# A change to a kernel

A Trainium2 kernel in Tile for eight cores. Each change is traced through the code before it is run; then its result is given, and at the end why.

## The inputs

From the reference program:

~~~python
kernel_name = 'mk_decoder_preln_d1_seqx_r8_d85b9a'
~~~

The reference program's inputs, by name, type and shape, before any split over the cores:

~~~text
x: bfloat16 [16, 56, 128]
ctx_1024: bfloat16 [16, 1500, 128]
fside_BxS2_0: bfloat16 [16, 1500]
L0_attn_qkv_w: bfloat16 [384, 128]
L0_attn_qkv_b: bfloat16 [384]
L0_attn_proj_w: bfloat16 [128, 128]
L0_attn_proj_b: bfloat16 [128]
L0_xattn_Wq: bfloat16 [128, 128]
L0_xattn_Wk: bfloat16 [128, 128]
L0_xattn_Wv: bfloat16 [128, 128]
L0_xattn_Wo: bfloat16 [128, 128]
L0_ffn_Wg: bfloat16 [128, 32]
L0_ffn_W1: bfloat16 [32, 128, 64]
L0_ffn_W2: bfloat16 [32, 64, 128]
L0_ffn_W3: bfloat16 [32, 128, 64]
L0_ffn_Ws1: bfloat16 [128, 128]
L0_ffn_Ws2: bfloat16 [128, 128]
L0_ffn_Ws3: bfloat16 [128, 128]
~~~

## The kernel

This version passes the check below. Lines that stand in the diff are not repeated here, as marked.

~~~python
import math
from concourse import mybir
import concourse.bass as bass
F32 = mybir.dt.float32
BF = mybir.dt.bfloat16
I32 = mybir.dt.int32
ACT = mybir.ActivationFunctionType
ALU = mybir.AluOpType
AX = mybir.AxisListType
NB, S, D, H, HD = 2, 56, 128, 16, 8
SK, KC, NCH = 1500, 125, 12
NE, HE, NP = 32, 64, 17
T = NB * S
SCALE = 1.0 / math.sqrt(HD)
EPS = 1e-5
def input_shard_spec():
    ax = ("core_a", "core_b", "hbm")
    return {
        "x": (ax, None, None),
        "ctx_1024": (ax, None, None),
        "fside_BxS2_0": (ax, None),
    }
def kernel(tc, ins, outs):
    nc = tc.nc
    out = outs[0]
    with (
        tc.sbuf_pool(name="const", bufs=1) as cp,
        tc.sbuf_pool(name="work", bufs=1) as wp,
# ... lines 29 to 108 stand in the diff
        nc.vector.bn_aggr(mv[:], st[:])
        rs1 = wp.tile([T, 1], F32, name="rs1")
        nc.scalar.activation(rs1[:], mv[:, 1:2], ACT.Ln, bias=epsT[0:T])
# ... lines 112 to 121 stand in the diff
        wT = cp.tile([128, 3, D], BF, name="wT")
        wtP = ps_sc()
# ... lines 124 to 149 stand in the diff
            for r in range(2):
                nc.tensor.matmul(sP[64 * b:64 * b + 64, r, 0:448], lhsT=kT[64 * r:64 * r + 64, 64 * b:64 * b + 64],
# ... lines 152 to 221 stand in the diff
            vP = ps_ms()
            nc.tensor.matmul(vP[:, 0:n], lhsT=onesD[:], rhs=sq[:], start=True, stop=True)
            rs = wp.tile([128, n], F32, name="rs" + tag)
            nc.scalar.activation(rs[:], vP[:, 0:n], ACT.Ln, bias=epsT[:])
            nc.scalar.activation(rs[:], rs[:], ACT.Exp, scale=-0.5)
            return rs
# ... lines 228 to 326 stand in the diff
~~~

## The check

Each version is built for the chip and then run in the instruction-level simulator with its race detector on. The run must end, and the outputs must be finite and agree with the reference within bounds. A version can fail by a data race, a semaphore race, a deadlock, NaN or inf, wrong values, a read of memory that it has not written, or a refusal by the build. The simulator fills memory that was never written with NaN and refuses most reads of bytes that still belong to an earlier tile. Tile gives a tile its slot at its first write; tiles of one tag take their slots in the order in which the code first writes them, while other ready work may be reordered; a deadlock over slots is found when the kernel is built. The race detector takes semaphore waits and drains, with what follows from them, as order. Queue order serves between TensorE's matmuls and transposes, except in the row-tile case below; on another engine it does not order a compute instruction's write after an earlier compute instruction's read, whatever the distance. It also counts as data races, when nothing orders them, two engines on one PSUM bank and 32-partition quadrant, reads included; two matmuls from different row tiles of one tiling mode into one bank and quadrant; and two Pool instructions in which different Q7 cores both read or both write the same 16 partitions, the cores being counted from each operand's start partition. A wait on an engine's compute instruction covers its earlier compute instructions. Most reads of SBUF or PSUM bytes last written under another tensor's name are refused, padding included.

## Change 1, to the kernel above

~~~diff
--- before.py
+++ after.py
@@ -29,80 +29,52 @@
         tc.sbuf_pool(name="rot", bufs=4) as rp,
         tc.psum_pool(name="ps", bufs=2) as pp,
     ):
-        def ps_sc():
-            return pp.tile([128, 2, 512], F32, name="sc", tag="sc")
+        def ps_sc(dt=F32):
+            return pp.tile([128, 2, 512 if dt == F32 else 1024], dt, name="sc", tag="sc")
         def ps_ms():
             return pp.tile([128, 512], F32, name="ms", tag="ms")
         def ps_acc():
             return pp.tile([128, 512], F32, name="acc", tag="acc")
+        nc.scalar.preload_act_table_set("natural_log_exp_and_others")
         xN = cp.tile([T, D], BF, name="xN")
         nc.sync.dma_start(out=xN[:], in_=ins["x"][:, :, :].rearrange("b s d -> (b s) d"))
         qkvN = cp.tile([128, 3, D], BF, name="qkvN")
         nc.scalar.dma_start(out=qkvN[:], in_=ins["L0_attn_qkv_w"][:, :].rearrange("(c e) d -> e c d", c=3))
+        ctxN = cp.tile([KC, NB, NCH, D], BF, name="ctxN")
+        nc.sync.dma_start(out=ctxN[:, 0], in_=ins["ctx_1024"][0].rearrange("(p c) d -> p c d", c=NCH))
         qb = cp.tile([128, 1], BF, name="qb")
         bvr = cp.tile([1, D], BF, name="bvr")
         pbr = cp.tile([1, D], BF, name="pbr")
         qkvb = ins["L0_attn_qkv_b"]
+        wN = cp.tile([128, 5, D], BF, name="wN")
+        nc.sync.dma_start(out=wN[:, 1], in_=ins["L0_xattn_Wk"][:, :])
+        nc.sync.dma_start(out=wN[:, 2], in_=ins["L0_xattn_Wv"][:, :])
+        nc.sync.dma_start(out=wN[:, 0], in_=ins["L0_attn_proj_w"][:, :])
+        nc.sync.dma_start(out=wN[:, 3], in_=ins["L0_xattn_Wq"][:, :])
+        idI = cp.tile([128, 128], I32, name="idI")
+        nc.gpsimd.iota(idI[:], pattern=[[1, 128]], base=0, channel_multiplier=-1)
+        hI = cp.tile([128, 16], I32, name="hI")
+        nc.gpsimd.iota(hI[:], pattern=[[-8, 16]], base=0, channel_multiplier=1)
+        epsT = cp.tile([128, 1], F32, name="epsT")
+        nc.vector.memset(epsT[:], EPS)
+        vld = cp.tile([1, 128], BF, name="vld")
+        nc.vector.memset(vld[:], 1.0)
+        nc.vector.memset(vld[:, 56:64], 0.0)
+        nc.vector.memset(vld[:, 120:128], 0.0)
+        ones1 = cp.tile([1, T], BF, name="ones1")
+        nc.vector.memset(ones1[:], 1.0)
+        onesD = cp.tile([128, 128], BF, name="onesD")
+        nc.vector.memset(onesD[:], 1.0 / D)
+        xnT = wp.tile([128, NB, 64], BF, name="xnT")
+        nc.vector.memset(xnT[:], 0.0)
+        IC = cp.tile([128, 256], BF, name="IC")
+        ident = IC[:, 0:128]
+        nc.vector.tensor_scalar(ident, idI[:], 0.0, None, ALU.is_equal)
+        biasN = cp.tile([KC, NB, NCH], BF, name="biasN")
+        nc.gpsimd.dma_start(out=biasN[:], in_=ins["fside_BxS2_0"][:, :].rearrange("b (p c) -> p b c", c=NCH))
         nc.gpsimd.dma_start(out=qb[:], in_=qkvb[0:128].rearrange("(p o) -> p o", o=1))
         nc.gpsimd.dma_start(out=bvr[:], in_=qkvb[256:384].rearrange("(o p) -> o p", o=1))
         nc.gpsimd.dma_start(out=pbr[:], in_=ins["L0_attn_proj_b"][:].rearrange("(o p) -> o p", o=1))
-        ctxN = cp.tile([KC, NB, NCH, D], BF, name="ctxN")
-        nc.sync.dma_start(out=ctxN[:, 0], in_=ins["ctx_1024"][0].rearrange("(p c) d -> p c d", c=NCH))
-        wN = cp.tile([128, 5, D], BF, name="wN")
-        for i, (n, q) in enumerate((
-            ("L0_attn_proj_w", nc.scalar), ("L0_xattn_Wk", nc.sync), ("L0_xattn_Wv", nc.sync),
-            ("L0_xattn_Wq", nc.scalar), ("L0_xattn_Wo", nc.sync))):
-            q.dma_start(out=wN[:, i], in_=ins[n][:, :])
-        nc.sync.dma_start(out=ctxN[:, 1], in_=ins["ctx_1024"][1].rearrange("(p c) d -> p c d", c=NCH))
-        biasN = cp.tile([KC, NB, NCH], BF, name="biasN")
-        nc.gpsimd.dma_start(out=biasN[:], in_=ins["fside_BxS2_0"][:, :].rearrange("b (p c) -> p b c", c=NCH))
-        wgN = cp.tile([128, NE], BF, name="wgN")
-        nc.sync.dma_start(out=wgN[:], in_=ins["L0_ffn_Wg"][:, :])
-        w1 = cp.tile([128, NP * 128], BF, name="w1")
-        w3 = cp.tile([128, NP * 128], BF, name="w3")
-        w2 = cp.tile([128, NP, D], BF, name="w2")
-        for wt, n, ns in ((w1, "L0_ffn_W1", "L0_ffn_Ws1"), (w3, "L0_ffn_W3", "L0_ffn_Ws3")):
-            nc.sync.dma_start(out=wt[:, 0:128], in_=ins[ns][:, :])
-            nc.sync.dma_start(out=wt[:, 128:].rearrange("d (e h) -> d e h", h=HE),
-                              in_=ins[n][:, :, :].rearrange("e d h -> d e h"))
-        nc.sync.dma_start(out=w2[:, 0], in_=ins["L0_ffn_Ws2"][:, :])
-        nc.sync.dma_start(out=w2[:, 1:], in_=ins["L0_ffn_W2"][:, :, :].rearrange("(p a) h d -> (a h) p d", a=2))
-        idI = cp.tile([128, 128], I32, name="idI")
-        nc.gpsimd.iota(idI[:], pattern=[[1, 128]], base=0, channel_multiplier=-1)
-        IC = cp.tile([128, 256], BF, name="IC")
-        ident = IC[:, 0:128]
-        nc.vector.tensor_scalar(ident, idI[:], 0.0, None, ALU.is_equal)
-        nc.vector.tensor_scalar(IC[:, 128:256], ident, 1.0 / D, None, ALU.subtract)
-        hI = cp.tile([128, 16], I32, name="hI")
-        nc.gpsimd.iota(hI[:], pattern=[[-8, 16]], base=0, channel_multiplier=1)
-        m16 = cp.tile([128, 16], F32, name="m16")
-        nc.vector.tensor_scalar(m16[:], hI[:], 0.0, None, ALU.is_ge)
-        nc.vector.scalar_tensor_tensor(m16[:], hI[:], 7.0, m16[:], ALU.is_le, ALU.mult)
-        m8 = cp.tile([128, 8], F32, name="m8")
-        nc.vector.tensor_tensor(m8[:], m16[:, 0:8], m16[:, 8:16], ALU.add)
-        m4 = cp.tile([128, 4], F32, name="m4")
-        nc.vector.tensor_tensor(m4[:], m8[:, 0:4], m8[:, 4:8], ALU.add)
-        m8x = cp.tile([128, 8, T], BF, name="m8x")
-        nc.gpsimd.tensor_copy(m8x[:], m8[:].unsqueeze(2).to_broadcast([128, 8, T]))
-        onesD = cp.tile([128, 128], BF, name="onesD")
-        nc.gpsimd.memset(onesD[:], 1.0 / D)
-        vld = cp.tile([1, 128], BF, name="vld")
-        nc.gpsimd.memset(vld[:], 1.0)
-        nc.gpsimd.memset(vld[:, 56:64], 0.0)
-        nc.gpsimd.memset(vld[:, 120:128], 0.0)
-        ones1 = cp.tile([1, T], BF, name="ones1")
-        nc.gpsimd.memset(ones1[:], 1.0)
-        epsT = cp.tile([128, 1], F32, name="epsT")
-        nc.gpsimd.memset(epsT[:], EPS)
-        dmP = ps_ms()
-        nc.tensor.matmul(dmP[:, 0:32], lhsT=vld[:], rhs=ones1[:, 0:32], start=True, stop=True)
-        denM = cp.tile([128, 32], BF, name="denM")
-        nc.vector.tensor_copy(denM[:], dmP[:, 0:32])
-        pbc = cp.tile([1, D], BF, name="pbc")
-        pbs = cp.tile([1, 1], F32, name="pbs")
-        nc.vector.reduce_sum(pbs[:], pbr[:], axis=AX.X)
-        nc.vector.tensor_scalar(pbs[:], pbs[:], 1.0 / D, None, ALU.mult)
-        nc.vector.tensor_scalar(pbc[:], pbr[:], pbs[:, 0:1], None, ALU.subtract)
         st = wp.tile([T, 6], F32, name="st")
         mv = wp.tile([T, 2], F32, name="mv")
         nc.vector.bn_stats(st[:], xN[:])
@@ -112,10 +84,6 @@
         nc.scalar.activation(rs1[:], rs1[:], ACT.Exp, scale=-0.5)
         xn = wp.tile([T, D], BF, name="xn")
         nc.vector.tensor_scalar(xn[:], xN[:], mv[:, 0:1], rs1[:, 0:1], ALU.subtract, ALU.mult)
-        xcN = wp.tile([T, D], BF, name="xcN")
-        nc.vector.tensor_scalar(xcN[:], xN[:], mv[:, 0:1], None, ALU.subtract)
-        xnT = wp.tile([128, NB, 64], BF, name="xnT")
-        nc.gpsimd.memset(xnT[:], 0.0)
         xnP = ps_ms()
         nc.tensor.matmul(xnP[:, 0:T], lhsT=xn[:], rhs=ident[0:T, 0:T], start=True, stop=True)
         nc.vector.tensor_copy(xnT[:, :, 0:S], xnP[:, 0:T].rearrange("p (b s) -> p b s", b=NB))
@@ -124,26 +92,40 @@
         for i in range(3):
             nc.tensor.matmul(wtP[:, 0, i * 128:(i + 1) * 128], lhsT=qkvN[:, i], rhs=ident, start=True, stop=True)
         nc.scalar.copy(wT[:].rearrange("p c d -> p (c d)"), wtP[:, 0, 0:384])
+        m16 = cp.tile([128, 16], F32, name="m16")
+        nc.vector.tensor_scalar(m16[:], hI[:], 0.0, None, ALU.is_ge)
+        nc.vector.scalar_tensor_tensor(m16[:], hI[:], 7.0, m16[:], ALU.is_le, ALU.mult)
+        m8 = cp.tile([128, 8], F32, name="m8")
+        nc.vector.tensor_tensor(m8[:], m16[:, 0:8], m16[:, 8:16], ALU.add)
+        m4 = cp.tile([128, 4], F32, name="m4")
+        nc.vector.tensor_tensor(m4[:], m8[:, 0:4], m8[:, 4:8], ALU.add)
+        m8x = cp.tile([128, 8, S], BF, name="m8x")
+        nc.gpsimd.tensor_copy(m8x[:], m8[:].unsqueeze(2).to_broadcast([128, 8, S]))
+        dmP = ps_acc()
+        nc.tensor.matmul(dmP[:, 0:32], lhsT=vld[:], rhs=ones1[:, 0:32], start=True, stop=True)
+        denM = cp.tile([128, 32], BF, name="denM")
+        nc.vector.tensor_copy(denM[:], dmP[:, 0:32])
+        nc.vector.tensor_scalar(IC[:, 128:256], ident, 1.0 / D, None, ALU.subtract)
         qP = ps_sc()
         xf = xnT[:].rearrange("p b s -> p (b s)")
         nc.tensor.matmul(qP[:, 0, 0:128], lhsT=wT[:, 0], rhs=xf, start=True, stop=True)
-        nc.tensor.matmul(qP[:, 0, 128:256], lhsT=wT[:, 1], rhs=xf, start=True, stop=True)
-        nc.tensor.matmul(qP[:, 0, 256:384], lhsT=xf, rhs=wT[:, 2], start=True, stop=False)
-        nc.tensor.matmul(qP[:, 0, 256:384], lhsT=vld[:], rhs=bvr[:], start=False, stop=True)
+        nc.tensor.matmul(qP[:, 1, 0:128], lhsT=wT[:, 1], rhs=xf, start=True, stop=True)
+        nc.tensor.matmul(qP[:, 1, 256:384], lhsT=xf, rhs=wT[:, 2], start=True, stop=False)
+        nc.tensor.matmul(qP[:, 1, 256:384], lhsT=vld[:], rhs=bvr[:], start=False, stop=True)
         qT = wp.tile([128, T], BF, name="qT")
         kT = wp.tile([128, 128], BF, name="kT")
         vS = wp.tile([128, D], BF, name="vS")
         nc.vector.tensor_scalar(qT[:].rearrange("p (b s) -> p b s", b=NB),
                                 qP[:, 0, 0:128].rearrange("p (b s) -> p b s", b=NB)[:, :, 0:S],
                                 qb[:, 0:1], None, ALU.add)
-        nc.scalar.copy(kT[:], qP[:, 0, 128:256])
-        nc.scalar.copy(vS[:], qP[:, 0, 256:384])
+        nc.scalar.copy(kT[:], qP[:, 1, 0:128])
+        nc.scalar.copy(vS[:], qP[:, 1, 256:384])
         qbd1 = wp.tile([128, NB, 8, S], BF, name="qbd1")
         def blockdiag(dst, src):
             for b in range(NB):
                 nc.vector.tensor_tensor(
                     dst[:, b], src[:, b * S:(b + 1) * S].unsqueeze(1).to_broadcast([128, 8, S]),
-                    m8x[:, :, 0:S], ALU.mult)
+                    m8x[:], ALU.mult)
         blockdiag(qbd1, qT)
         sP = ps_sc()
         for b in range(NB):
@@ -152,70 +134,56 @@
                                  rhs=qbd1[64 * r:64 * r + 64, b].rearrange("p h s -> p (h s)"), start=True, stop=True)
         p1 = wp.tile([128, 896], BF, name="p1")
         nc.scalar.activation(p1[:].rearrange("p (r n) -> p r n", r=2), sP[:, :, 0:448], ACT.Exp, scale=SCALE)
-        def pv(acc, lhs, den, p, rows, first, last):
+        def pv_half(o, lhs, p, rows, start, stop):
             for g in range(4):
                 pr = slice(32 * g, 32 * g + 32)
-                rhs = p[rows, 224 * g:224 * g + 224]
-                nc.tensor.matmul(acc[pr, 0:224], lhsT=lhs[rows, pr], rhs=rhs, start=first, stop=last, skip_group_check=True,
-                                 tile_position=(rows.start, 32 * g))
-            for g in range(4):
-                pr = slice(32 * g, 32 * g + 32)
-                rhs = p[rows, 224 * g:224 * g + 224]
-                nc.tensor.matmul(acc[pr, 224:448], lhsT=den[rows, 0:32], rhs=rhs, start=False, stop=last, skip_group_check=True,
-                                 tile_position=(rows.start, 32 * g))
+                l = lhs[rows, pr] if lhs.shape[-1] == 128 else lhs[rows, 0:32]
+                nc.tensor.matmul(o[pr, :], lhsT=l, rhs=p[rows, 224 * g:224 * g + 224],
+                                 start=start, stop=stop, skip_group_check=True, tile_position=(rows.start, 32 * g))
+        aD, aU = ps_sc(), ps_sc()
+        for b in range(NB):
+            pv_half(aD[:, b, 0:224], denM, p1, slice(64 * b, 64 * b + 64), True, True)
+        for b in range(NB):
+            pv_half(aU[:, b, 0:224], vS, p1, slice(64 * b, 64 * b + 64), True, True)
         un1 = wp.tile([128, 4, NB, S], BF, name="un1")
-        for b in range(NB):
-            acc = ps_acc()
-            pv(acc, vS, denM, p1, slice(64 * b, 64 * b + 64), True, True)
-            r = rp.tile([128, 4, S], F32, name="rec")
-            nc.vector.reciprocal(r[:], acc[:, 224:448].rearrange("p (h s) -> p h s", h=4))
-            nc.vector.tensor_tensor(un1[:, :, b], acc[:, 0:224].rearrange("p (h s) -> p h s", h=4), r[:], ALU.mult)
+        ri = wp.tile([128, NB, 224], F32, name="ri")
+        nc.scalar.activation(ri[:], aD[:, :, 0:224], ACT.Ln)
+        nc.scalar.activation(ri[:], ri[:], ACT.Exp, scale=-1.0)
+        for b in range(NB):
+            nc.vector.tensor_tensor(un1[:, :, b], aU[:, b, 0:224].rearrange("p (h s) -> p h s", h=4),
+                                    ri[:, b].rearrange("p (h s) -> p h s", h=4), ALU.mult)
         PM = cp.tile([128, 4, 256], BF, name="PM")
         OM = cp.tile([128, 4, 256], BF, name="OM")
-        for wi, dst in ((0, PM), (4, OM)):
-            tP = ps_ms()
+        def masked_w(dst, wi):
+            tP = ps_acc()
             nc.tensor.matmul(tP[:, 0:256], lhsT=wN[:, wi], rhs=IC[:], start=True, stop=True)
+            tS = wp.tile([128, 256], BF, name="tS%d" % wi)
+            nc.vector.tensor_copy(tS[:], tP[:, 0:256])
             for h in range(4):
-                nc.scalar.mul(dst[:, h], tP[:, 0:256], m4[:, h:h + 1])
+                nc.gpsimd.tensor_scalar(dst[:, h], tS[:], m4[:, h:h + 1], 1.0, ALU.mult, ALU.mult)
+        masked_w(PM, 0)
+        pbc = cp.tile([1, D], BF, name="pbc")
+        pbs = cp.tile([1, 1], F32, name="pbs")
+        nc.vector.reduce_sum(pbs[:], pbr[:], axis=AX.X)
+        nc.vector.tensor_scalar(pbs[:], pbs[:], 1.0 / D, None, ALU.mult)
+        nc.vector.tensor_scalar(pbc[:], pbr[:], pbs[:, 0:1], None, ALU.subtract)
+        xcN = wp.tile([T, D], BF, name="xcN")
+        nc.vector.tensor_scalar(xcN[:], xN[:], mv[:, 0:1], None, ALU.subtract)
         wT2 = cp.tile([128, 3, D], BF, name="wT2")
         tP = ps_ms()
         for i in range(3):
             nc.tensor.matmul(tP[:, i * 128:(i + 1) * 128], lhsT=wN[:, 1 + i], rhs=ident, start=True, stop=True)
-        nc.scalar.copy(wT2[:].rearrange("p c d -> p (c d)"), tP[:, 0:384])
-        ctxT = cp.tile([128, NB, NCH * KC], BF, name="ctxT")
-        KT = cp.tile([128, NB, NCH * KC], BF, name="KT")
-        V = cp.tile([KC, NB, NCH, D], BF, name="V")
-        eb = cp.tile([KC, NB, NCH], F32, name="eb")
-        nc.scalar.activation(eb[:], biasN[:], ACT.Exp)
-        ebB = cp.tile([KC, NB, NCH, 32], BF, name="ebB")
-        nc.gpsimd.tensor_copy(ebB[:], eb[:].unsqueeze(3).to_broadcast([KC, NB, NCH, 32]))
-        for b in range(NB):
-            for q in range(3):
-                tb = pp.tile([128, 4, 128], BF, name="msb", tag="ms")
-                for j in range(4):
-                    c = 4 * q + j
-                    nc.tensor.transpose(tb[:, j, 0:KC], ctxN[:, b, c], ident[0:KC, 0:KC])
-                cs = slice(500 * q, 500 * q + 500)
-                nc.vector.tensor_copy(ctxT[:, b, cs].rearrange("p (j k) -> p j k", j=4), tb[:, :, 0:KC])
-                kv = ps_ms()
-                nc.tensor.matmul(kv[:, 0:500], lhsT=wT2[:, 0], rhs=ctxT[:, b, cs], start=True, stop=True)
-                nc.scalar.copy(KT[:, b, cs], kv[:, 0:500])
-                vp = ps_ms()
-                for j in range(4):
-                    c = 4 * q + j
-                    nc.tensor.matmul(vp[0:KC, 128 * j:128 * j + 128], lhsT=ctxT[:, b, c * KC:(c + 1) * KC],
-                                     rhs=wT2[:, 1], start=True, stop=True)
-                nc.vector.tensor_tensor(V[:, b, 4 * q:4 * q + 4], vp[0:KC].rearrange("p (j d) -> p j d", j=4),
-                                        eb[:, b, 4 * q:4 * q + 4].unsqueeze(2).to_broadcast([KC, 4, D]), ALU.mult)
+        nc.vector.tensor_copy(wT2[:].rearrange("p c d -> p (c d)"), tP[:, 0:384])
         xP = ps_ms()
-        for k, (src, br) in enumerate(((xN, pbr), (xcN, pbc))):
+        for k, (src, br) in enumerate(((xcN, pbc), (xN, pbr))):
             o = xP[:, k * T:(k + 1) * T]
-            nc.tensor.matmul(o, lhsT=src[:], rhs=ident[0:T, 0:T], start=True, stop=False)
-            nc.tensor.matmul(o, lhsT=br[:], rhs=ones1[:], start=False, stop=False)
+            nc.tensor.matmul(o, lhsT=src[:], rhs=ident[0:T, 0:T], start=k == 0, stop=False, skip_group_check=True)
+            nc.tensor.matmul(o, lhsT=br[:], rhs=ones1[:], start=False, stop=False, skip_group_check=True)
+        for k in range(2):
             for h in range(4):
-                nc.tensor.matmul(o, lhsT=PM[:, h, k * 128:k * 128 + 128],
-                                 rhs=un1[:, h].rearrange("p b s -> p (b s)"), start=False, stop=h == 3)
-        xc1 = xP[:, T:2 * T]
+                nc.tensor.matmul(xP[:, k * T:(k + 1) * T], lhsT=PM[:, h, 128 - k * 128:256 - k * 128],
+                                 rhs=un1[:, h].rearrange("p b s -> p (b s)"), start=False, stop=h == 3, skip_group_check=True)
+        xc1 = xP[:, 0:T]
         def rstd(xc, n, tag):
             sq = wp.tile([128, n], BF, name="sq" + tag)
             nc.scalar.activation(sq[:], xc, ACT.Square)
@@ -228,99 +196,176 @@
         xh = wp.tile([128, T], BF, name="xh")
         nc.vector.tensor_copy(xh[:], xc1)
         rs2 = rstd(xc1, T, "2")
-        xl = wp.tile([128, T], BF, name="xl")
-        nc.vector.tensor_tensor(xl[:], xc1, xh[:], ALU.subtract)
-        x1T = wp.tile([128, T], F32, name="x1T")
-        nc.vector.tensor_copy(x1T[:], xP[:, 0:T])
-        q2P = ps_ms()
+        q2P = ps_acc()
         nc.tensor.matmul(q2P[:, 0:T], lhsT=wT2[:, 2], rhs=xh[:], start=True, stop=True)
         q2 = wp.tile([128, T], BF, name="q2")
         nc.vector.tensor_tensor(q2[:], q2P[:, 0:T], rs2[:], ALU.mult)
         qbd2 = wp.tile([128, NB, 8, S], BF, name="qbd2")
         blockdiag(qbd2, q2)
-        yO = wp.tile([S, NB, D], BF, name="yO")
-        for b in range(NB):
-            acc = ps_acc()
-            for c in range(NCH):
-                sc = ps_sc()
-                for r in range(2):
-                    nc.tensor.matmul(sc[0:KC, r, 0:448], lhsT=KT[64 * r:64 * r + 64, b, c * KC:(c + 1) * KC],
-                                     rhs=qbd2[64 * r:64 * r + 64, b].rearrange("p h s -> p (h s)"), start=True, stop=True)
-                pt = rp.tile([KC, 896], BF, name="pt")
-                nc.scalar.activation(pt[:].rearrange("p (r n) -> p r n", r=2), sc[0:KC, :, 0:448], ACT.Exp, scale=SCALE)
-                pv(acc, V[:, b, c], ebB[:, b, c], pt, slice(0, KC), c == 0, c == NCH - 1)
-            r = rp.tile([128, 4, S], F32, name="rec")
-            nc.vector.reciprocal(r[:], acc[:, 224:448].rearrange("p (h s) -> p h s", h=4))
-            un = wp.tile([128, 4, S], BF, name="un%d" % b)
-            nc.vector.tensor_tensor(un[:], acc[:, 0:224].rearrange("p (h s) -> p h s", h=4), r[:], ALU.mult)
-            bs = slice(b * S, b * S + S)
-            x2P = ps_ms()
-            nc.tensor.matmul(x2P[:, S:2 * S], lhsT=ident, rhs=xh[:, bs], start=True, stop=False)
-            nc.tensor.matmul(x2P[:, S:2 * S], lhsT=ident, rhs=xl[:, bs], start=False, stop=False)
+        ctxT = cp.tile([128, NB, NCH * KC], BF, name="ctxT")
+        KT = cp.tile([128, NB, NCH * KC], BF, name="KT")
+        V = cp.tile([KC, NB, NCH, D], BF, name="V")
+        eb = cp.tile([KC, NB, NCH], F32, name="eb")
+        nc.scalar.activation(eb[:], biasN[:], ACT.Exp)
+        ebB = cp.tile([KC, NB, NCH, 32], BF, name="ebB")
+        nc.gpsimd.tensor_copy(ebB[:], eb[:].unsqueeze(3).to_broadcast([KC, NB, NCH, 32]))
+        def kv_side(b, wide):
+            for q in range(3):
+                if wide:
+                    tb = ps_sc(BF)[:, 0, 0:512].rearrange("p (j k) -> p j k", j=4)
+                else:
+                    tb = pp.tile([128, 4, 128], BF, name="msb", tag="ms")
+                for j in range(4):
+                    nc.tensor.transpose(tb[:, j, 0:KC], ctxN[:, b, 4 * q + j], ident[0:KC, 0:KC])
+                cs = slice(500 * q, 500 * q + 500)
+                nc.vector.tensor_copy(ctxT[:, b, cs].rearrange("p (j k) -> p j k", j=4), tb[:, :, 0:KC])
+                kv = ps_sc()[:, 0] if wide else ps_ms()
+                nc.tensor.matmul(kv[:, 0:500], lhsT=wT2[:, 0], rhs=ctxT[:, b, cs], start=True, stop=True)
+                (nc.scalar.copy if wide else nc.vector.tensor_copy)(KT[:, b, cs], kv[:, 0:500])
+                vp = ps_sc()[:, 0] if wide else ps_ms()
+                for j in range(4):
+                    c = 4 * q + j
+                    nc.tensor.matmul(vp[0:KC, 128 * j:128 * j + 128], lhsT=ctxT[:, b, c * KC:(c + 1) * KC],
+                                     rhs=wT2[:, 1], start=True, stop=True)
+                nc.vector.tensor_tensor(V[:, b, 4 * q:4 * q + 4], vp[0:KC].rearrange("p (j d) -> p j d", j=4),
+                                        eb[:, b, 4 * q:4 * q + 4].unsqueeze(2).to_broadcast([KC, 4, D]), ALU.mult)
+        kv_side(0, True)
+        nc.sync.dma_start(out=ctxN[:, 1], in_=ins["ctx_1024"][1].rearrange("(p c) d -> p c d", c=NCH))
+        nc.sync.dma_start(out=wN[:, 4], in_=ins["L0_xattn_Wo"][:, :])
+        wgN = cp.tile([128, NE], BF, name="wgN")
+        nc.sync.dma_start(out=wgN[:], in_=ins["L0_ffn_Wg"][:, :])
+        w1 = cp.tile([128, NP * 128], BF, name="w1")
+        w3 = cp.tile([128, NP * 128], BF, name="w3")
+        w2 = cp.tile([128, NP, D], BF, name="w2")
+        for wt, n, ns in ((w1, "L0_ffn_W1", "L0_ffn_Ws1"), (w3, "L0_ffn_W3", "L0_ffn_Ws3")):
+            nc.sync.dma_start(out=wt[:, 0:128], in_=ins[ns][:, :])
+            nc.sync.dma_start(out=wt[:, 128:].rearrange("d (e h) -> d e h", h=HE),
+                              in_=ins[n][:, :, :].rearrange("e d h -> d e h"))
+        nc.sync.dma_start(out=w2[:, 0], in_=ins["L0_ffn_Ws2"][:, :])
+        nc.sync.dma_start(out=w2[:, 1:], in_=ins["L0_ffn_W2"][:, :, :].rearrange("(p a) h d -> (a h) p d", a=2))
+        xl = wp.tile([128, T], BF, name="xl")
+        x1T = wp.tile([128, T], F32, name="x1T")
+        un = [wp.tile([128, 4, S], BF, name="un%d" % b) for b in range(NB)]
+        accs = [None, None]
+        def scores(b, c):
+            sc = ps_sc()
+            for r in range(2):
+                nc.tensor.matmul(sc[0:KC, r, 0:448], lhsT=KT[64 * r:64 * r + 64, b, c * KC:(c + 1) * KC],
+                                 rhs=qbd2[64 * r:64 * r + 64, b].rearrange("p h s -> p (h s)"), start=True, stop=True)
+            return sc
+        def expo(sc):
+            pt = rp.tile([KC, 896], BF, name="pt")
+            nc.scalar.activation(pt[:].rearrange("p (r n) -> p r n", r=2), sc[0:KC, :, 0:448], ACT.Exp, scale=SCALE)
+            return pt
+        steps = [(b, c) for b in range(NB) for c in range(NCH)]
+        scq = [scores(*steps[0]), scores(*steps[1])]
+        for i, (b, c) in enumerate(steps):
+            if c == 0:
+                accs[b] = ps_acc()
+            pt = expo(scq.pop(0))
+            if i + 2 < len(steps):
+                scq.append(scores(*steps[i + 2]))
+            pv_half(accs[b][:, 0:224], V[:, b, c], pt, slice(0, KC), c == 0, c == NCH - 1)
+            pv_half(accs[b][:, 224:448], ebB[:, b, c], pt, slice(0, KC), False, c == NCH - 1)
+            if i == 0:
+                nc.vector.tensor_tensor(xl[:], xc1, xh[:], ALU.subtract)
+                nc.vector.tensor_copy(x1T[:], xP[:, T:2 * T])
+                kv_side(1, False)
+                masked_w_late = True
+            if c == NCH - 1:
+                r = wp.tile([128, 4, S], F32, name="rec%d" % b)
+                rv = accs[b][:, 224:448].rearrange("p (h s) -> p h s", h=4)
+                if b == 0:
+                    nc.vector.reciprocal(r[:], rv)
+                else:
+                    nc.scalar.activation(r[:], rv, ACT.Ln)
+                    nc.scalar.activation(r[:], r[:], ACT.Exp, scale=-1.0)
+                nc.vector.tensor_tensor(un[b][:], accs[b][:, 0:224].rearrange("p (h s) -> p h s", h=4), r[:], ALU.mult)
+                if b == 0:
+                    tP = ps_ms()
+                    nc.tensor.matmul(tP[:, 0:256], lhsT=wN[:, 4], rhs=IC[:], start=True, stop=True)
+                    tS = wp.tile([128, 256], BF, name="tS4")
+                    nc.vector.tensor_copy(tS[:], tP[:, 0:256])
+                    for h in range(4):
+                        nc.gpsimd.tensor_scalar(OM[:, h], tS[:], m4[:, h:h + 1], 1.0, ALU.mult, ALU.mult)
+        x2P = ps_ms()
+        nc.tensor.matmul(x2P[:, 0:T], lhsT=ident, rhs=xh[:], start=True, stop=False, skip_group_check=True)
+        nc.tensor.matmul(x2P[:, 0:T], lhsT=ident, rhs=xl[:], start=False, stop=False, skip_group_check=True)
+        for b in range(NB):
             for h in range(4):
-                nc.tensor.matmul(x2P[:, S:2 * S], lhsT=OM[:, h, 128:256], rhs=un[:, h], start=False, stop=h == 3)
+                nc.tensor.matmul(x2P[:, b * S:b * S + S], lhsT=OM[:, h, 128:256], rhs=un[b][:, h], start=False, stop=h == 3,
+                                 skip_group_check=True)
+        for b in range(NB):
             for h in range(4):
-                nc.tensor.matmul(x2P[:, 0:S], lhsT=OM[:, h, 0:128], rhs=un[:, h], start=h == 0, stop=h == 3)
-            rs3 = rstd(x2P[:, S:2 * S], S, "3%d" % b)
-            xn3 = wp.tile([128, S], BF, name="xn3%d" % b)
-            nc.vector.tensor_tensor(xn3[:], x2P[:, S:2 * S], rs3[:], ALU.mult)
-            x2 = wp.tile([128, S], F32, name="x2%d" % b)
-            nc.vector.tensor_tensor(x2[:], x2P[:, 0:S], x1T[:, bs], ALU.add)
-            x2h = wp.tile([128, 2, S], BF, name="x2h%d" % b)
-            nc.gpsimd.tensor_copy(x2h[:, 0], x2[:])
-            nc.gpsimd.tensor_tensor(x2h[:, 1], x2[:], x2h[:, 0], ALU.subtract)
-            lP = ps_ms()
-            nc.tensor.matmul(lP[0:S, 0:NE], lhsT=xn3[:], rhs=wgN[:], start=True, stop=True)
-            L = wp.tile([S, NE], F32, name="L%d" % b)
-            nc.vector.tensor_copy(L[:], lP[0:S, 0:NE])
-            mx = wp.tile([S, 8], F32, name="mx%d" % b)
-            nc.vector.max(mx[:], L[:])
-            nm = wp.tile([S, 1], F32, name="nm%d" % b)
-            nc.vector.tensor_scalar(nm[:], mx[:, 0:1], -1.0, None, ALU.mult)
-            ex = wp.tile([S, NE], F32, name="ex%d" % b)
-            sm = wp.tile([S, 1], F32, name="sm%d" % b)
-            nc.scalar.activation(ex[:], L[:], ACT.Exp, bias=nm[:], accum_out=sm[:])
-            nc.vector.reciprocal(sm[:], sm[:])
-            nc.vector.scalar_tensor_tensor(ex[:], L[:], mx[:, 3:4], ex[:], ALU.is_ge, ALU.mult)
-            wt = wp.tile([S, NE], BF, name="wt%d" % b)
-            nc.vector.tensor_scalar(wt[:], ex[:], sm[:, 0:1], None, ALU.mult)
-            g = wp.tile([128, NP, S], BF, name="g%d" % b)
-            for lo, n in ((0, 9), (9, 8)):
-                w = n * S
-                h1 = ps_ms()
-                for p in range(n):
-                    nc.tensor.matmul(h1[:, p * S:p * S + S], lhsT=w1[:, (lo + p) * 128:(lo + p + 1) * 128], rhs=xn3[:],
+                nc.tensor.matmul(x2P[:, T + b * S:T + b * S + S], lhsT=OM[:, h, 0:128], rhs=un[b][:, h], start=False,
+                                 stop=h == 3, skip_group_check=True)
+        rs3 = rstd(x2P[:, 0:T], T, "3")
+        nc.scalar.preload_act_table_set("silu_and_others")
+        xn3 = wp.tile([128, T], BF, name="xn3")
+        nc.vector.tensor_tensor(xn3[:], x2P[:, 0:T], rs3[:], ALU.mult)
+        mP = ps_acc()
+        nc.tensor.matmul(mP[0:T, 0:NE], lhsT=xn3[:], rhs=wgN[:], start=True, stop=True)
+        h1s = ps_acc()
+        nc.tensor.matmul(h1s[:, 0:T], lhsT=w1[:, 0:128], rhs=xn3[:], start=True, stop=True)
+        nc.tensor.matmul(h1s[:, 128:128 + T], lhsT=w3[:, 0:128], rhs=xn3[:], start=True, stop=True)
+        L = wp.tile([T, NE], F32, name="L")
+        nc.vector.tensor_copy(L[:], mP[0:T, 0:NE])
+        mx = wp.tile([T, 8], F32, name="mx")
+        nc.vector.max(mx[:], L[:])
+        nm = wp.tile([T, 1], F32, name="nm")
+        nc.vector.tensor_scalar(nm[:], mx[:, 0:1], -0.5, None, ALU.mult)
+        th = wp.tile([T, NE], F32, name="th")
+        nc.scalar.activation(th[:], L[:], ACT.Tanh, bias=nm[:], scale=0.5)
+        e1 = wp.tile([T, NE], F32, name="e1")
+        nc.vector.tensor_scalar(e1[:], th[:], -1.0, 1.0, ALU.mult, ALU.add)
+        nc.vector.reciprocal(e1[:], e1[:])
+        sm = wp.tile([T, 1], F32, name="sm")
+        nc.vector.scalar_tensor_tensor(e1[:], th[:], 1.0, e1[:], ALU.add, ALU.mult, accum_out=sm[:])
+        nc.vector.reciprocal(sm[:], sm[:])
+        nc.vector.scalar_tensor_tensor(e1[:], L[:], mx[:, 3:4], e1[:], ALU.is_ge, ALU.mult)
+        wt = wp.tile([T, NE], BF, name="wt")
+        nc.vector.tensor_scalar(wt[:], e1[:], sm[:, 0:1], None, ALU.mult)
+        g = wp.tile([128, NP, T], BF, name="g")
+        ss = wp.tile([128, T], BF, name="ss")
+        nc.scalar.activation(ss[:], h1s[:, 0:T], ACT.Silu)
+        nc.vector.tensor_tensor(g[:, 0], ss[:], h1s[:, 128:128 + T], ALU.mult)
+        x2 = wp.tile([128, T], F32, name="x2")
+        nc.vector.tensor_tensor(x2[:], x2P[:, T:2 * T], x1T[:], ALU.add)
+        x2h = wp.tile([128, 2, T], BF, name="x2h")
+        nc.gpsimd.tensor_copy(x2h[:, 0], x2[:])
+        nc.gpsimd.tensor_tensor(x2h[:, 1], x2[:], x2h[:, 0], ALU.subtract)
+        hh = []
+        W = 4 * T
+        for q in range(4):
+            hP = ps_sc()
+            for k, w in enumerate((w1, w3)):
+                for j in range(4):
+                    p = 1 + 4 * q + j
+                    nc.tensor.matmul(hP[:, k, j * T:(j + 1) * T], lhsT=w[:, p * 128:(p + 1) * 128], rhs=xn3[:],
                                      start=True, stop=True)
-                e1 = rp.tile([128, 9 * S], F32, name="e1")
-                nc.scalar.activation(e1[:, 0:w], h1[:, 0:w], ACT.Exp, scale=-1.0)
-                s1 = rp.tile([128, 9 * S], F32, name="s1")
-                nc.vector.tensor_scalar(e1[:, 0:w], e1[:, 0:w], 1.0, None, ALU.add)
-                nc.vector.reciprocal(e1[:, 0:w], e1[:, 0:w])
-                nc.vector.tensor_tensor(s1[:, 0:w], h1[:, 0:w], e1[:, 0:w], ALU.mult)
-                h3 = ps_ms()
-                for p in range(n):
-                    nc.tensor.matmul(h3[:, p * S:p * S + S], lhsT=w3[:, (lo + p) * 128:(lo + p + 1) * 128], rhs=xn3[:],
-                                     start=True, stop=True)
-                g1 = g[:, lo:lo + n].rearrange("p a s -> p (a s)")
-                nc.vector.tensor_tensor(g1, s1[:, 0:w], h3[:, 0:w], ALU.mult)
-                f = 1 if lo == 0 else 0
-                wb = ps_ms()
-                for p in range(f, n):
-                    for k in range(2):
-                        e0 = 2 * (lo + p - 1) + k
-                        nc.tensor.matmul(wb[64 * k:64 * k + 64, p * S:p * S + S], lhsT=wt[:, e0:e0 + 1].to_broadcast([S, HE]),
-                                         rhs=ident[0:S, 0:S], start=True, stop=True)
-                nc.vector.tensor_tensor(g1[:, f * S:w], g1[:, f * S:w], wb[:, f * S:w], ALU.mult)
-            yP = ps_ms()
-            nc.tensor.matmul(yP[0:S, 0:D], lhsT=x2h[:, 0], rhs=ident, start=True, stop=False)
-            nc.tensor.matmul(yP[0:S, 0:D], lhsT=x2h[:, 1], rhs=ident, start=False, stop=False)
-            for p in range(NP):
-                nc.tensor.matmul(yP[0:S, 0:D], lhsT=g[:, p], rhs=w2[:, p], start=False, stop=p == NP - 1)
-            nc.vector.tensor_copy(yO[:, b], yP[0:S, 0:D])
-        every = wp.tile([S, 8, NB, D], BF, name="every")
+            wb = ps_ms()
+            for j in range(4):
+                for k in range(2):
+                    e0 = 2 * (4 * q + j) + k
+                    nc.tensor.matmul(wb[64 * k:64 * k + 64, j * T:(j + 1) * T], lhsT=wt[:, e0:e0 + 1].to_broadcast([T, HE]),
+                                     rhs=ident[0:T, 0:T], start=True, stop=True)
+            sg = rp.tile([128, W], BF, name="sg")
+            nc.scalar.activation(sg[:], hP[:, 0, 0:W], ACT.Silu)
+            wbs = rp.tile([128, W], BF, name="wbs")
+            nc.scalar.copy(wbs[:], wb[:, 0:W])
+            gq = g[:, 1 + 4 * q:5 + 4 * q].rearrange("p a s -> p (a s)")
+            nc.vector.tensor_tensor(sg[:], sg[:], hP[:, 1, 0:W], ALU.mult)
+            nc.vector.tensor_tensor(gq, sg[:], wbs[:], ALU.mult)
+        yP = ps_acc()
+        nc.tensor.matmul(yP[0:T, 0:D], lhsT=x2h[:, 0], rhs=ident, start=True, stop=False)
+        nc.tensor.matmul(yP[0:T, 0:D], lhsT=x2h[:, 1], rhs=ident, start=False, stop=False)
+        for p in range(NP):
+            nc.tensor.matmul(yP[0:T, 0:D], lhsT=g[:, p], rhs=w2[:, p], start=False, stop=p == NP - 1)
+        yO = wp.tile([T, D], BF, name="yO")
+        nc.vector.tensor_copy(yO[:], yP[0:T, 0:D])
+        every = wp.tile([T, 8, D], BF, name="every")
         with tc.collective(replica_groups=[list(range(8))], shared_outs=[every[:]], sems=1) as cc:
             (recv,) = cc.sems
-            cc.remote_dma_broadcast_einops(every[:].rearrange("p r b d -> p r (b d)"), yO[:].rearrange("p b d -> p (b d)"),
-                                           remote_sem=recv, repeat="R p f -> S p R f")
+            cc.remote_dma_broadcast_einops(every[:], yO[:], remote_sem=recv, repeat="R p f -> S p R f")
             cc.wait_inc(recv, 16, acquire=[every[:]])
-        nc.sync.dma_start(out=out[:, :, :].rearrange("g s d -> s g d"), in_=every[:].rearrange("p r b d -> p (r b) d"))
+        nc.sync.dma_start(out=out[:, :, :].rearrange("(r b) s d -> (b s) r d", b=NB), in_=every[:])
~~~

### Trace

1. The diff in order, without judgement.
   - Setup: `ps_sc` gains a dtype; an activation table preload is added. Loads are reordered and memsets move from Pool to Vector.
   - `wtP` stays; masks move later. `m8x` shrinks to `[128, 8, S]`, and `dmP` moves to tag `acc`.
   - `qP`: K and V move to bank 1.
   - Self attention: `pv` becomes `pv_half`, with `aD`, `aU` on tag `sc` and `ri` from Ln/Exp.
   - `masked_w` uses Pool. `xP` is reordered (centred half first) with one `start`.
   - `kv_side`, `scores`, `expo` pipeline the cross attention.
   - Tail: both batches together, T=112. Gate through Tanh, Silu activation, `hP` on `sc`, `every` as `[T, 8, D]`.

2. PSUM size. `sc` holds `[128, 2, 512]` F32 or `[128, 2, 1024]` BF, 4096 bytes either way, two slots: 4 banks. `ms` and `acc` take 2 each. The total is 8 banks, which is what the chip has.

3. Can the slots of `sc` deadlock? First writes run `wtP`, `qP`, `sP`, `aD`, `aU`, nine tiles of `kv_side(0, True)`, 24 score tiles, four `hP`. `aU` needs the slot of `sP`, freed by the Exp into `p1`, which does not depend on `aU`. In the loop, `scq` holds two tiles; `pt = expo(scq.pop(0))` frees one before `scores(*steps[i + 2])`. At i=0 scores for step 2 are written, at i=12 step 14, at i=21 step 23, and afterwards none. No cycle here.

4. Slots of `ms` and `acc`. `xP` stays open until i=0, where `xl` and `x1T` read it before `kv_side(1, False)` asks for further `ms` tiles; those reads need only `xP` and `xh`. `x2P` is last read by `x2`, emitted before the first `wb`. `acc` runs `dmP`, `masked_w`, `q2P`, `accs[0]`, `accs[1]`, `mP`, `h1s`, `yP`. `mP` needs `accs[0]`, long finished, and `h1s` needs `accs[1]`, consumed by `un[1]`. Each release precedes its need.

5. Do two row tiles meet in a bank in self attention? `pv_half(aD[:, b, 0:224], denM, p1, slice(64 * b, 64 * b + 64), True, True)`: b=0 is row 0 into bank 0, b=1 is row 64 into bank 1; g picks the column tile. `aU` is another tile. `sP` and `sc` put row tile r into bank r. All separated.

6. Written bits in cross attention. At c=0 the four V matmuls start on quadrants g=0..3 and clear the whole bank there; then the `ebB` half has `False`, finds clear bits in columns 224:448 and overwrites. At c=5 both accumulate; c=11 stops. The Trainium skill's PSUM page allows one `first_mm` per bank and quadrant with disjoint columns. TensorE keeps issue order, and all are row tile 0.

7. Bits in `xP` and `x2P`. In `xP`, k=0 opens columns 0:112 with `start=k == 0`; k=1 writes 112:224 with clear bits, overwriting, then `br` adds, then four `PM` terms each. `PM[:, h, 128 - k * 128:256 - k * 128]` gives the centred half for k=0, matching `xcN, pbc`; `xc1 = xP[:, 0:T]` and `x1T` from `T:2 * T` agree. In `x2P` the ident matmul starts on 0:112; b=0, h=0 at column 112 overwrites 56 columns, and b=1, h=0 at 168 the next 56. Sums hold.

8. `qP` bank 1: the K matmul finishes, then V's start clears bits only; K's data stays. V adds `vld` times `bvr` over its own columns. ScalarE reads bank 1 and VectorE bank 0, so the readers do not meet.

9. Other reader pairs: `hP[:, 0]` by ScalarE and `hP[:, 1]` by VectorE are different banks. `h1s` is read by Silu, then by the multiply that needs `ss`. `xc1` is read by both engines, but Tile orders same-bank accesses of one tensor by two engines. `accs[1]` is read by Ln, then by the product that needs `r`.

10. The bf16 transposes in `tb`: 125 columns is odd, so the last word zeroes the half-word at column 125 of each 128-wide block. The next block starts at 128, and the read takes only `0:KC`. Starts lie at 256-byte steps, so pairs are aligned words.

11. Padding keys. `xnT` is zeroed before its copy, so `kT` columns 56:64 are zero and `p1` rows there are exp(0)=1. `denM` is zero there through `vld`, and `vS` rows are zero too. `aD` sums 56 positive terms, so Ln is finite.

12. Operand rules. Pool `tensor_scalar` reads `tS` (copied from PSUM by VectorE) and `m4`, all in SBUF, all starting at partition 0, so cores match partitions. Each vector product takes one PSUM tensor: `aU` with `ri`, `hP` with `sg`, `h1s` with `ss`. Widths are 4·112=448, inside a bank.

13. The gate. `nm` is -mx/2, so `th` = tanh((L-mx)/2), at most about 0; (1+th)/(1-th) equals exp(L-mx). The divisor `e1` lies in 1 to 2, so no inf. `sm` is meant to be the sum of all 32 through `accum_out` on `scalar_tensor_tensor`. Is that a sum, rather than a fold by the second ALU op? The printed lines do not tell; it replaces the summed Exp, and a sum is the natural reading.

14. Expert indices. q=0, j=0 gives p=1, e0=0,1; q=2, j=1 gives p=10, e0=18,19; q=3, j=3 gives p=16, e0=30,31. `w2[:, 1:]` pairs experts the same way. `g[:, 0]` is the shared expert, unweighted. The matmuls over `wt` read 112 rows, all written.

15. Activation tables. `Silu` and `Tanh` follow a preload of `silu_and_others`. The skill's ScalarE page says a missing function gives wrong results, but that a compiler pass loads a set before any activation that needs one, so a moved preload would cost time only.

16. Output. `every` is `[112, 8, 128]` with row (b s); `"(r b) s d -> (b s) r d"`: b strides 56·128 and s 128, so they merge into one step of 128. Broadcast shapes remain `p R f` and `p f`. `wait_inc` acquires `every` before the store. Semaphore handling is otherwise unchanged.

17. Late loads: `ctxN[:, 1]` and `wN[:, 4]` are issued before `kv_side(1, False)` and the `OM` matmul in program order, and Tile places those waits. `OM` is filled at i=11, before `x2P`.

18. Weighing: no race, slot cycle or unwritten read has appeared. The riskiest new access is the `start=False` group in shared banks, closed by the single earlier `start` on each bank and quadrant. The residual doubt is `accum_out` and the preload call. The forecast is a pass.

Verdict before the run: it passes the check (chance of passing: 80 in 100).

### Result

The version passed the check.

## Why change 1 passed

A near version read memory that it had not written, or went out of bounds:

~~~text
concourse.bass_interp.WorkerFailure: Worker process crashed during simulation: 1 (exit code 1), 2 (exit code 1), 3 (exit code 1), 4 (exit code 1), 5 (exit code 1), 6 (exit code 1), 7 (exit code 1), 8 (exit code 1)
Worker 1 raised RuntimeError: Attempt to read data for sbuf tensor wT2_260 (id: 48) accessed memory that's uninitialized
(The other workers' errors are in this exception's `raised`, and on stderr.)
~~~

From that version to this one:

~~~diff
--- before.py
+++ after.py
@@ -170,4 +170,9 @@
         xcN = wp.tile([T, D], BF, name="xcN")
         nc.vector.tensor_scalar(xcN[:], xN[:], mv[:, 0:1], None, ALU.subtract)
+        wT2 = cp.tile([128, 3, D], BF, name="wT2")
+        tP = ps_ms()
+        for i in range(3):
+            nc.tensor.matmul(tP[:, i * 128:(i + 1) * 128], lhsT=wN[:, 1 + i], rhs=ident, start=True, stop=True)
+        nc.vector.tensor_copy(wT2[:].rearrange("p c d -> p (c d)"), tP[:, 0:384])
         xP = ps_ms()
         for k, (src, br) in enumerate(((xcN, pbc), (xN, pbr))):
@@ -192,5 +197,4 @@
         nc.vector.tensor_copy(xh[:], xc1)
         rs2 = rstd(xc1, T, "2")
-        wT2 = cp.tile([128, 3, D], BF, name="wT2")
         q2P = ps_acc()
         nc.tensor.matmul(q2P[:, 0:T], lhsT=wT2[:, 2], rhs=xh[:], start=True, stop=True)
@@ -199,8 +203,4 @@
         qbd2 = wp.tile([128, NB, 8, S], BF, name="qbd2")
         blockdiag(qbd2, q2)
-        tP = ps_ms()
-        for i in range(3):
-            nc.tensor.matmul(tP[:, i * 128:(i + 1) * 128], lhsT=wN[:, 1 + i], rhs=ident, start=True, stop=True)
-        nc.vector.tensor_copy(wT2[:].rearrange("p c d -> p (c d)"), tP[:, 0:384])
         ctxT = cp.tile([128, NB, NCH * KC], BF, name="ctxT")
         KT = cp.tile([128, NB, NCH * KC], BF, name="KT")
~~~

The change is a reordering on a large scale, and the point at which the near version broke is the order of first write and first read of `wT2`. The query projection reads it early: `nc.tensor.matmul(q2P[:, 0:T], lhsT=wT2[:, 2], rhs=xh[:], start=True, stop=True)`. In the passing version the three matmuls over `wN[:, 1 + i]` and `nc.vector.tensor_copy(wT2[:].rearrange("p c d -> p (c d)"), tP[:, 0:384])` stand before `xP`, so the writer comes first in program order and Tile derives the dependency from it.

In the near version that block stood after `blockdiag(qbd2, q2)`. The `q2P` matmul then had no earlier writer to wait for, and all eight workers crashed; worker 1 names `wT2_260` as uninitialized. The message names the tensor, not the instruction, but the `q2P` matmul is the only read of `wT2` ahead of that copy.

Tile takes an instruction's dependencies from the accesses traced before it, so a read follows only writes already traced; the message agrees with this. The other moved pieces keep the same order: `ident` is written before `xnP`, `m8x` before `blockdiag`, `IC[:, 128:256]` before `masked_w(PM, 0)`, and the load of `ctxN[:, 1]` before `kv_side(1, False)`.

On a chip. No chip run of this version is shown, and a pass in the simulator leaves that open.

The trace in hindsight. The forecast was right, but no step tested `wT2`, where the near version broke; steps 14, 16 and 17 checked other writers and step 18 says only that no unwritten read appeared. Steps 3 to 7 closed the slots, row tiles and written bits.

Step 13 guessed at `accum_out` as a sum and step 18 left the preload call in doubt; the pass bears out the sum for the check's inputs and shows that the preload call builds and runs.

To carry over. When a change moves blocks of a Tile kernel about, list every read of each moved tile and confirm that its writer still stands earlier in program order, since Tile can make a read wait only for a write already traced.
